# A change to a kernel

A Trainium2 kernel in Tile. Each change is traced through the code before it is run; then its result is given, and at the end why.

## The inputs

The reference program's inputs, by name, type and shape:

~~~text
L0_attn_a_x: float32 [8, 256, 128]
L0_attn_a_Mq: float32 [128, 512]
L0_attn_a_Mk: float32 [128, 512]
L0_attn_a_Mv: float32 [128, 128]
L0_attn_b_wq: float32 [128, 128]
L0_attn_b_w_down: float32 [128, 64]
L0_attn_b_wk_up: float32 [64, 128]
L0_attn_b_wv_up: float32 [64, 128]
L0_attn_b_wo: float32 [128, 128]
L0_ffn_w_gate: float32 [128, 8]
L0_ffn_b_gate: float32 [8]
L0_ffn_W1: float32 [8, 128, 512]
L0_ffn_b1: float32 [8, 512]
L0_ffn_W2: float32 [8, 512, 128]
L0_ffn_b2: float32 [8, 128]
~~~

## The kernel

This version passes the check below. Parts that the changes do not touch are left out, as marked.

~~~python
from contextlib import ExitStack
import concourse.bass as bass
import concourse.tile as tile
from concourse import mybir
from concourse.bass import ts
from concourse.masks import make_identity
from concourse._compat import with_exitstack
F32 = mybir.dt.float32
I32 = mybir.dt.int32
BF16 = mybir.dt.bfloat16
AF = mybir.ActivationFunctionType
ALU = mybir.AluOpType
AX = mybir.AxisListType
P = 128
EPS = 1e-5
PAGE = 32
ROPE_THETA = 10000.0
@with_exitstack
def kernel_body(
    ctx: ExitStack,
    tc: tile.TileContext,
    x: bass.AP,
# ... lines 23 to 41 left out
):
    nc = tc.nc
    B, T, D = x.shape
    E, _, FF = W1.shape
    L = w_down.shape[1]
    KS = 64
    HA = Mq.shape[1] // KS
    NT = 4
    NG = B * T // (NT * P)
    NM = FF // P
    TH = B * T // 2
    NTH = TH // P
    CAP = 192
    NS = E * CAP // P
    const = ctx.enter_context(tc.tile_pool(name="const", bufs=1))
    xp = ctx.enter_context(tc.tile_pool(name="xp", bufs=7))
    ln = ctx.enter_context(tc.tile_pool(name="ln", bufs=2))
    big = ctx.enter_context(tc.tile_pool(name="big", bufs=2))
    mid = ctx.enter_context(tc.tile_pool(name="mid", bufs=2))
    sm = ctx.enter_context(tc.tile_pool(name="sm", bufs=4))
    PSUM = bass.MemoryType.PSUM
    pm = ctx.enter_context(tc.tile_pool(name="pm", bufs=3, space=PSUM))
    ps = ctx.enter_context(tc.tile_pool(name="ps", bufs=2, space=PSUM))
    po = ctx.enter_context(tc.tile_pool(name="po", bufs=1, space=PSUM))
    hbm = ctx.enter_context(tc.tile_pool(name="hbm", bufs=1, space=bass.MemoryType.DRAM))
    def misc(name):
        return pm.tile([P, 512], F32, tag="m", name=name)
    def accum(name):
        return po.tile([P, 512], F32, tag="o", name=name)
    def expert(name):
        return pm.tile([P, 512], F32, tag="m", name=name)
    def two_banks(name):
        return ps.tile([P, 2, 512], F32, tag="s", name=name)
    def new_x(name):
        return xp.tile([P, NT, D], F32, tag="x", name=name)
    x_rows = x.rearrange("b t d -> (b t) d")
    xs = [new_x(f"x_in{g}") for g in range(NG)]
    def load_x(g):
        nc.sync.dma_start(
            xs[g], x_rows[ts(g, NT * P), :].rearrange("(n p) d -> p n d", p=P)
        )
    def const_tile(shape, name, src, eng=None):
        t = const.tile(shape, F32, tag=name, name=name)
        (eng or nc.sync).dma_start(t, src)
        return t
# ... lines 87 to 92 left out
    wg_sb = const_tile([D, E], "wg_sb", w_gate)
    bg_sb = const_tile([P, E], "bg_sb", b_gate.partition_broadcast(P))
    b1_rows = const_tile([E * NM, P], "b1_rows", b1.rearrange("e (m p) -> (e m) p", p=P))
    b2_rows = const_tile([E, D], "b2_rows", b2)
    W1_sb = const.tile([D, E, FF], F32, tag="W1_sb", name="W1_sb")
    W2_sb = const.tile([P, E, NM, D], F32, tag="W2_sb", name="W2_sb")
# ... lines 99 to 110 left out
    b2x = const.tile([P, NS // 3, 3, D], F32, tag="b2x", name="b2x")
    b2_pairs = b2.rearrange("(p two) d -> two p d", two=2)
    nc.sync.dma_start(b2x[:, :, 0, :], b2_pairs[0].partition_broadcast(P))
    nc.sync.dma_start(b2x[0:64, :, 1, :], b2_pairs[0].partition_broadcast(64))
    nc.sync.dma_start(b2x[64:P, :, 1, :], b2_pairs[1].partition_broadcast(64))
    nc.sync.dma_start(b2x[:, :, 2, :], b2_pairs[1].partition_broadcast(P))
    ident = const.tile([P, P], F32, tag="ident", name="ident")
    make_identity(nc, ident)
    ones = const.tile([P, P], F32, tag="ones", name="ones")
    nc.gpsimd.memset(ones, 1.0)
    earlier = const.tile([P, P], F32, tag="earlier", name="earlier")
    nc.gpsimd.affine_select(
        earlier, ones, [[1, P]], ALU.is_gt, 0.0, base=0, channel_multiplier=-1
    )
    zeros = mid.tile([P, 4 * D], F32, tag="u3", name="zeros", bufs=1)
    nc.gpsimd.memset(zeros, 0.0)
    over = const.tile([P, 1], F32, tag="over", name="over")
    nc.gpsimd.memset(over, 0.0)
    neg_half = const.tile([P, NT], F32, tag="neg_half", name="neg_half")
    nc.gpsimd.memset(neg_half, -0.5)
    section = [col[:, r : r + 1] for r in range(4)]
    even_v, odd_v = col[:, 4:5], col[:, 5:6]
    first = col[:, 6:14]
    region = const.tile([P, E], F32, tag="region", name="region")
    nc.vector.tensor_scalar(region, first, -float(TH), float(TH * E), ALU.mult, ALU.add)
    base = const.tile([P, E], F32, tag="base", name="base")
    nc.vector.tensor_scalar(base, first, -float(CAP), float(CAP * E), ALU.mult, ALU.add)
    b1T = const.tile([P, E * NM], F32, tag="b1T", name="b1T")
    b2T = const.tile([P, E], F32, tag="b2T", name="b2T")
    pb = misc("pb")
    nc.tensor.transpose(pb[:, 0 : E * NM], b1_rows, ident[: E * NM, : E * NM])
    nc.tensor.transpose(pb[:, 64 : 64 + E], b2_rows, ident[:E, :E])
    nc.scalar.copy(b1T, pb[:, 0 : E * NM])
    nc.scalar.copy(b2T, pb[:, 64 : 64 + E])
    extra = const.tile([P, 2, 4, T], BF16, tag="extra", name="extra")
    eighth = page[:, 0, T - 1 : T]
    behind = [section[(r + 1) % 4] for r in range(4)]
    mask_q = mid.tile([P, T], F32, tag="u1", name="mask_q", bufs=1)
    mask_k = mid.tile([P, T], F32, tag="u2", name="mask_k", bufs=1)
    nc.vector.scalar_tensor_tensor(
        mask_q, page[:, 0, :], eighth, page[:, 0, :], ALU.mult, ALU.subtract
    )
    nc.vector.tensor_scalar(mask_q, mask_q, -1.0, None, ALU.mult)
# ... lines 154 to 157 left out
    sum_w = const.tile([P, 4, 32], F32, tag="sum_w", name="sum_w")
# ... lines 159 to 161 left out
    vz = [const.tile([P, NT, 4, D], F32, tag=f"vz{k}", name=f"vz{k}") for k in range(2)]
    for k in range(2):
        nc.gpsimd.memset(vz[k], 0.0)
    top = [const.tile([P, 2, P], F32, tag=f"top{b}", name=f"top{b}") for b in range(2)]
    for b in range(2):
        nc.gpsimd.memset(top[b], 0.0)
    def layernorm_T(xt, name, h=None):
        mv = sm.tile([P, NT, 2], F32, tag="mv", name=f"mv_{name}")
        for i in range(NT):
            st = sm.tile([P, 6], F32, tag="st", name=f"st_{name}_{i}")
            nc.vector.bn_stats(st, xt[:, i, :])
            nc.vector.bn_aggr(mv[:, i, :], st)
        rstd = sm.tile([P, NT], F32, tag="rstd", name=f"rstd_{name}")
        ve = sm.tile([P, NT], F32, tag="ve", name=f"ve_{name}")
        nc.vector.tensor_scalar(ve, mv[:, :, 1], EPS, None, ALU.add)
        nc.gpsimd.tensor_tensor(rstd, ve, neg_half, ALU.pow)
        if h is None:
            h = ln.tile([P, NT, D], F32, tag="h", name=f"h_{name}", bufs=1)
        pt = misc(f"pt_{name}")
        for i in range(NT):
            nc.vector.tensor_scalar(
                h[:, i, :], xt[:, i, :], mv[:, i, 0:1], rstd[:, i : i + 1],
                ALU.subtract, ALU.mult,
            )
            nc.tensor.transpose(pt[:, ts(i, P)], h[:, i, :], ident)
        hT = ln.tile([P, NT * P], F32, tag="hT", name=f"hT_{name}")
        nc.scalar.copy(hT, pt)
        return hT
    def add_transposed(xt, yT, name):
        pt = misc(f"pt_{name}")
        for i in range(NT):
            nc.tensor.transpose(pt[:, ts(i, P)], yT[:, ts(i, P)], ident)
        xn = new_x(f"x_{name}")
        nc.vector.tensor_add(
            xn.rearrange("p n d -> p (n d)"), xt.rearrange("p n d -> p (n d)"), pt
        )
        return xn
    def attn_a(g, xt):
        n = f"a{g}"
        hT = layernorm_T(xt, n)
        qT = big.tile([P, HA, HA, 32], F32, tag="q8", name=f"qT_{n}")
        kT = big.tile([P, HA, HA, 32], F32, tag="k8", name=f"kT_{n}")
        for j0 in range(0, HA, 2):
            for w_sb, dst in ((Mq_sb, qT), (Mk_sb, kT)):
# ... lines 206 to 217 left out
                if dst is qT:
                    nc.scalar.mul(dv, src, 1.0 / KS ** 0.5)
                else:
                    nc.vector.tensor_copy(dv, src)
        pv = misc(f"pv_{n}")
        for i in range(NT):
            nc.tensor.matmul(
                pv[:, ts(i, P)], lhsT=hT[:, ts(i, P)], rhs=Mv_sb, start=True, stop=True
            )
        v = mid.tile([P, NT, 2, 4, 16], F32, tag="u1", name=f"v_{n}", bufs=1)
        nc.scalar.copy(v.rearrange("p n c i d -> p (n c i d)"), pv)
        vs = mid.tile([P, 2, NT, 4, 16], F32, tag="u2", name=f"vs_{n}", bufs=1)
        for j in range(4):
            for i in range(4):
                nc.gpsimd.tensor_copy(
                    vs[ts(i, 32), :, :, j, :].rearrange("p c n d -> p n c d"),
                    v[ts(j, 32), :, :, i, :],
                )
        vs_b = vs.rearrange("p c (b n) j d -> p b c (n j d)", b=2)
        HH = HA // 2
        pav = [None]
        def scores(h):
            S = two_banks(f"S_{n}_{h}")
# ... lines 241 to 249 left out
            nmax = sm.tile([P, 2, 2], F32, tag="nmax", name=f"nmax_{n}_{h}")
# ... lines 251 to 253 left out
            ex = mid.tile([P, 2, 2, T], F32, tag="ex", name=f"ex_{n}_{h}", bufs=4)
            den = sm.tile([P, 2, 2], F32, tag="den", name=f"den_{n}_{h}")
# ... lines 256 to 261 left out
            rden = sm.tile([P, 2, 2], F32, tag="rden", name=f"rden_{n}_{h}")
            nc.vector.reciprocal(rden, den)
            vh = mid.tile([P, 2, 2, P], F32, tag="vh", name=f"vh_{n}_{h}")
            nc.gpsimd.tensor_tensor(
                vh, vs_b, rden.unsqueeze(3).to_broadcast([P, 2, 2, P]), ALU.mult
            )
            return ex, vh
        yT = mid.tile([P, 2, T], F32, tag="yT", name=f"yT_{n}", bufs=2)
        def values(h, ex, vh):
            if h % HH == 0:
                pav[0] = accum(f"pav_{n}_{h}").rearrange(
                    "p (b h j t) -> p b h j t", b=2, h=HH, j=2
                )
            for b in range(2):
                for c in range(2):
                    for q in range(4):
                        nc.tensor.matmul(
                            pav[0][ts(q, 32), b, h % HH, :, :],
                            lhsT=vh[:, b, c, ts(q, 32)],
                            rhs=ex[:, b, c, ts(q, 64)],
                            start=(c == 0),
                            stop=(c == 1),
                        )
            if h % HH == HH - 1:
                yv = yT[:, :, ts(h // HH, HH * 32)].rearrange("p b (h t) -> p b h t", t=32)
                tmp = mid.tile([P, 2, HH, 32], F32, tag="rden", name=f"ytmp_{n}_{h}", bufs=1)
                nc.vector.tensor_scalar(tmp, pav[0][:, :, :, 0, :], even_v, None, ALU.mult)
                nc.vector.scalar_tensor_tensor(
                    yv, pav[0][:, :, :, 1, :], odd_v, tmp, ALU.mult, ALU.add
                )
# ... lines 292 to 300 left out
    def ffn_dense(g, xt, n):
        n = f"{n}{g}"
        hT = layernorm_T(xt, n)
        pg = misc(f"pg_{n}")
# ... lines 305 to 308 left out
        def small(name):
            return sm.tile([P, NT, E], F32, tag=name, name=f"{name}_{n}", bufs=2)
        def row(name):
            return sm.tile([P, NT], F32, tag=name, name=f"{name}_{n}", bufs=2)
        def wide(t):
            return t.unsqueeze(2).to_broadcast([P, NT, E])
        def over_tiles(t):
            return t.unsqueeze(1).to_broadcast([P, NT, E])
        lg, d, eq, sc, ex, wt = (small(s) for s in ("lg", "d", "eq", "sc", "gex", "wt"))
        mx, m2, den, pr = (row(s) for s in ("mx", "m2", "gden", "pr"))
# ... lines 319 to 327 left out
        nc.vector.tensor_tensor(eq, sc, wide(m2), ALU.is_equal)
        nc.vector.tensor_reduce(den, ex, AX.X, ALU.add)
        nc.vector.reciprocal(pr, den)
        nc.vector.tensor_tensor(wt, eq, wide(pr), ALU.mult)
        pw = misc(f"pw_{n}")
        for i in range(NT):
            nc.tensor.transpose(pw[:E, ts(i, P)], wt[:, i, :], ident)
        wT = sm.tile([E, NT * P], F32, tag="wT", name=f"wT_{n}", bufs=1)
        nc.scalar.copy(wT, pw[:E, :])
        def hidden(e):
            h1 = big.tile([P, NM, NT * P], F32, tag="q8", name=f"h1_{n}_{e}")
            for m in range(NM):
                H = expert(f"H_{n}_{e}_{m}")
                bias = b1T[:, e * NM + m : e * NM + m + 1]
                nc.tensor.matmul(
                    H, lhsT=W1_sb[:, e, ts(m, P)], rhs=hT, start=True, stop=True
                )
                if m % 2 == 0:
                    nc.scalar.activation(h1[:, m, :], H, AF.Relu, bias=bias)
                else:
                    nc.vector.tensor_scalar(h1[:, m, :], H, bias, 0.0, ALU.add, ALU.max)
            return h1
        acc = mid.tile([P, NT * P], F32, tag="u1", name=f"acc_{n}", bufs=1)
        def project(e, h1):
            pw = misc(f"pwb_{n}_{e}")
            nc.tensor.matmul(pw, lhsT=sel[:, e, :], rhs=wT, start=True, stop=True)
            wb = mid.tile([P, NT * P], F32, tag="u2", name=f"wb_{n}_{e}", bufs=1)
            nc.scalar.copy(wb, pw)
            py = expert(f"py_{n}_{e}")
            for m in range(NM):
                nc.tensor.matmul(
                    py, lhsT=W2_sb[:, e, m, :], rhs=h1[:, m, :],
                    start=(m == 0), stop=(m == NM - 1),
                )
            dst = acc if e == 0 else mid.tile([P, NT * P], F32, tag="vh", name=f"part_{n}_{e}")
            nc.vector.scalar_tensor_tensor(dst, py, b2T[:, e : e + 1], wb, ALU.add, ALU.mult)
            if e:
                nc.gpsimd.tensor_add(acc, acc, dst)
        pending = None
        for e in range(E):
# ... lines 368 to 370 left out
            pending = now
            yield
        project(*pending)
        return add_transposed(xt, acc, n)
    to_expert = [hbm.tile([E, TH, D], F32, tag=f"tx{b}", name=f"tx{b}") for b in range(2)]
    of_expert = [hbm.tile([E * CAP, D], F32, tag=f"ox{b}", name=f"ox{b}") for b in range(2)]
    for b in range(2):
        for e in range(E):
            nc.gpsimd.dma_start(
                to_expert[b][e, 0:CAP, :].rearrange("(p n) d -> p (n d)", p=48),
                zeros[0:48, :],
            )
    def by_tile(buf):
        pairs = buf.rearrange("(p two) c d -> two p c d", two=2)
        def rows(two, lo, hi):
            return pairs[two, :, lo:hi, :].rearrange("p c d -> c p d")
        return (
            (rows(0, 0, P), slice(0, P), 0),
            (rows(0, P, CAP), slice(0, 64), 1),
            (rows(1, 0, 64), slice(64, P), 1),
            (rows(1, 64, CAP), slice(0, P), 2),
        )
    def ffn(half, xt, n):
        n = f"{n}{half}"
        hs = []
        pg = misc(f"pg_{n}")
        for k in range(2):
            h = ln.tile([P, NT, D], F32, tag="hf", name=f"hf_{n}_{k}", bufs=2)
            hT = layernorm_T(xt[k], f"{n}_{k}", h)
            hs.append(h)
            for i in range(NT):
                nc.tensor.matmul(
                    pg[:, ts(k * NT + i, E)], lhsT=hT[:, ts(i, P)], rhs=wg_sb,
                    start=True, stop=True,
                )
            yield
        def small(name):
            return sm.tile([P, NTH, E], F32, tag=f"r{name}", name=f"{name}_{n}", bufs=2)
        def row(name, dt=F32):
            return sm.tile([P, NTH], dt, tag=f"r{name}", name=f"{name}_{n}", bufs=2)
        def wide(t):
            return t.unsqueeze(2).to_broadcast([P, NTH, E])
        def over_tiles(t):
            return t.unsqueeze(1).to_broadcast([P, NTH, E])
        lg, d, eq, sc, ex, rk = (small(s) for s in ("lg", "d", "eq", "sc", "gex", "rk"))
        mx, m2, den, pr, ps_ = (row(s) for s in ("mx", "m2", "gden", "pr", "pos"))
        nc.vector.tensor_tensor(
            lg, pg[:, : NTH * E].rearrange("p (n e) -> p n e", e=E), over_tiles(bg_sb), ALU.add
        )
        nc.vector.tensor_reduce(mx, lg, AX.X, ALU.max)
        nc.vector.tensor_tensor(eq, lg, wide(mx), ALU.is_equal)
        nc.vector.tensor_tensor(sc, eq, over_tiles(first), ALU.mult)
        nc.vector.tensor_reduce(m2, sc, AX.X, ALU.max)
        nc.vector.tensor_tensor(eq, sc, wide(m2), ALU.is_equal)
        before = misc(f"before_{n}")
        nc.tensor.matmul(
            before[:, : NTH * E], lhsT=earlier, rhs=eq.rearrange("p n e -> p (n e)"),
            start=True, stop=False,
        )
        for i in range(NTH - 1):
            nc.tensor.matmul(
                before[:, (i + 1) * E : NTH * E],
                lhsT=ones,
                rhs=eq[:, i : i + 1, :].to_broadcast([P, NTH - 1 - i, E]),
                start=False,
                stop=(i == NTH - 2),
            )
        nc.vector.tensor_tensor(
            rk, before[:, : NTH * E].rearrange("p (n e) -> p n e", e=E), over_tiles(region),
            ALU.add,
        )
        nc.vector.tensor_tensor(rk, rk, eq, ALU.mult)
        nc.vector.tensor_reduce(ps_, rk, AX.X, ALU.add)
        pos = row("posi", I32)
        nc.vector.tensor_scalar(pos, ps_, float(E * TH - 1), None, ALU.min)
        puts = []
        for i in range(NTH):
            put = nc.gpsimd.indirect_dma_start(
                out=to_expert[half].rearrange("e c d -> (e c) d"),
                out_offset=bass.IndirectOffsetOnAxis(ap=pos[:, i : i + 1], axis=0),
                in_=hs[i // NT][:, i % NT, :],
                in_offset=None,
            )
            for other in puts:
                tc.declare_no_dep(put.ins, other.ins, reason="rows of their own")
            puts.append(put)
        yield
        nc.vector.tensor_tensor(d, lg, wide(mx), ALU.subtract)
        nc.scalar.activation(ex, d, AF.Exp)
        nc.vector.tensor_reduce(den, ex, AX.X, ALU.add)
        nc.vector.reciprocal(pr, den)
        before3 = before[:, : NTH * E].rearrange("p (n e) -> p n e", e=E)
        nc.vector.tensor_tensor(rk, before3, eq, ALU.mult)
        nc.vector.tensor_reduce(mx, rk, AX.X, ALU.max)
        nc.vector.tensor_tensor(rk, before3, over_tiles(base), ALU.add)
        nc.vector.tensor_tensor(rk, rk, eq, ALU.mult)
        nc.vector.tensor_reduce(ps_, rk, AX.X, ALU.add)
        pos2 = row("posi2", I32)
        nc.vector.tensor_scalar(pos2, ps_, float(E * CAP - 1), None, ALU.min)
        most = sm.tile([P, 1], F32, tag="most", name=f"most_{n}")
        nc.vector.tensor_reduce(most, mx, AX.X, ALU.max)
        nc.vector.tensor_tensor(over, over, most, ALU.max)
        rows = ln.tile([P, NS // 3, 3, D], F32, tag="rows", name=f"rows_{n}", bufs=2)
        for src, parts, place in by_tile(to_expert[half]):
            nc.sync.dma_start(rows[parts, :, place, :], src)
        yield
        rT = ln.tile([P, NS * P], F32, tag="rT", name=f"rT_{n}", bufs=1)
        flat = rows.rearrange("p a b d -> p (a b) d")
        for q in range(NS // 4):
            pt = misc(f"prt_{n}_{q}")
            for i in range(4):
                nc.tensor.transpose(pt[:, ts(i, P)], flat[:, 4 * q + i, :], ident)
            nc.any.tensor_copy(rT[:, ts(q, 512)], pt)
            yield
        def hidden(e):
            h1 = big.tile([P, NM, CAP], F32, tag="h1r", name=f"h1_{n}_{e}", bufs=3)
            for m2_ in range(NM // 2):
                H = expert(f"H_{n}_{e}_{m2_}")
                for j in range(2):
                    m = 2 * m2_ + j
                    nc.tensor.matmul(
                        H[:, ts(j, CAP)], lhsT=W1_sb[:, e, ts(m, P)],
                        rhs=rT[:, ts(e, CAP)], start=True, stop=True,
                    )
                for j in range(2):
                    m = 2 * m2_ + j
                    bias = b1T[:, e * NM + m : e * NM + m + 1]
                    if m2_ == 0:
                        nc.scalar.activation(h1[:, m, :], H[:, ts(j, CAP)], AF.Relu, bias=bias)
                    else:
                        nc.vector.tensor_scalar(
                            h1[:, m, :], H[:, ts(j, CAP)], bias, 0.0, ALU.add, ALU.max
                        )
            return h1
        ys = ln.tile([P, NS // 3, 3, D], F32, tag="rows", name=f"ys_{n}", bufs=2)
        def project(p, h1s):
            py = expert(f"py_{n}_{p}")
            for two, cols, place in ((0, slice(0, P), 0), (1, slice(64, CAP), 2)):
                for m in range(NM):
                    nc.tensor.matmul(
                        py[:, ts(place, D)], lhsT=h1s[two][:, m, cols],
                        rhs=W2_sb[:, 2 * p + two, m, :],
                        start=(m == 0), stop=(m == NM - 1),
                    )
            for m in range(NM):
                for two, cols in ((0, slice(P, CAP)), (1, slice(0, 64))):
                    nc.tensor.matmul(
                        py[ts(two, 64), ts(1, D)], lhsT=h1s[two][:, m, cols],
                        rhs=W2_sb[:, 2 * p + two, m, :],
                        start=(m == 0), stop=(m == NM - 1),
                    )
            nc.vector.tensor_tensor(
                ys[:, p, :, :], py[:, : 3 * D].rearrange("p (b d) -> p b d", b=3),
                b2x[:, p, :, :], ALU.add,
            )
        pending = None
        for p in range(E // 2):
            h1s = []
            for two in range(2):
                h1s.append(hidden(2 * p + two))
                if pending and two == 0:
                    project(*pending)
                yield
            pending = (p, h1s)
        project(*pending)
        nc.sync.dma_start(
            of_expert[half].rearrange("(t p) d -> p t d", p=P), ys.rearrange("p a b d -> p (a b) d")
        )
        yield
        yg = ln.tile([P, NTH, D], F32, tag="yg", name=f"yg_{n}", bufs=1)
        out_x = [new_x(f"x_{n}_{k}") for k in range(2)]
        for i in range(NTH):
            nc.gpsimd.indirect_dma_start(
                out=yg[:, i, :],
                out_offset=None,
                in_=of_expert[half],
                in_offset=bass.IndirectOffsetOnAxis(ap=pos2[:, i : i + 1], axis=0),
            )
            nc.vector.scalar_tensor_tensor(
                out_x[i // NT][:, i % NT, :], yg[:, i, :], pr[:, i : i + 1],
                xt[i // NT][:, i % NT, :], ALU.mult, ALU.add,
            )
        return out_x
    DH = 8
    def project_b(g, xt):
        n = f"b{g}"
        hT = layernorm_T(xt, n)
        def projected(name, lhs, rhs):
            p = misc(f"p{name}_{n}")
            for i in range(NT):
                nc.tensor.matmul(
                    p[:, ts(i, P)], lhsT=lhs[:, ts(i, P)], rhs=rhs, start=True, stop=True
                )
            return p
        def rotated(p, w, name):
            t1 = mid.tile([P, 2, 2 * D], F32, tag="u1", name=f"rt1_{name}_{n}", bufs=1)
            t2 = mid.tile([P, 2, D, 2], F32, tag="u2", name=f"rt2_{name}_{n}", bufs=1)
            nc.vector.tensor_tensor(
                t1, p.rearrange("p (b c) -> p b c", b=2),
                rope[:, 2 * w : 2 * w + 1, :].to_broadcast([P, 2, 2 * D]), ALU.mult,
            )
            p2 = p.rearrange("p (b c y) -> p b c y", b=2, y=2)
            s2 = rope[:, 2 * w + 1, :].rearrange("p (c y) -> p c y", y=2)
            for y in range(2):
                nc.vector.tensor_tensor(
                    t2[:, :, :, y], p2[:, :, :, 1 - y],
                    s2[:, :, y].unsqueeze(1).to_broadcast([P, 2, D]), ALU.mult,
                )
            rt = mid.tile([P, NT, D], F32, tag="u3", name=f"rt_{name}_{n}", bufs=1)
            nc.gpsimd.tensor_add(
                rt.rearrange("p n d -> p (n d)"),
                t1.rearrange("p b c -> p (b c)"),
                t2.rearrange("p b c y -> p (b c y)"),
            )
            pt = misc(f"prt_{name}_{n}")
            for i in range(NT):
                nc.tensor.transpose(pt[:, ts(i, P)], rt[:, i, :], ident)
            xT = big.tile([P, 4, 2, T], F32, tag=("q8", "k8")[w], name=f"{name}T_{n}")
            for r in range(4):
                nc.vector.scalar_tensor_tensor(
                    xT[:, r, :, :], pt.rearrange("p (b t) -> p b t", b=2), section[r],
                    extra[:, w, r : r + 1, :].to_broadcast([P, 2, T]), ALU.mult, ALU.add,
                )
            return xT
        qT = rotated(projected("q", hT, wq_sb), 0, "q")
        pl = misc(f"pl_{n}")
        nc.tensor.matmul(pl[:L, :], lhsT=wd_sb, rhs=hT, start=True, stop=True)
        latT = mid.tile([L, NT * P], F32, tag="vh", name=f"latT_{n}")
        nc.scalar.copy(latT, pl[:L, :])
        kT = rotated(projected("k", latT, wk_sb), 1, "k")
        pv = projected("v", latT, wv_sb).rearrange(
            "p (n g r d) -> p n g r d", n=NT, r=4, d=DH
        )
        for r in range(4):
            nc.scalar.copy(
                vz[g % 2][:, :, r, :].rearrange("p n (g r d) -> p n g r d", r=4, d=DH)[
                    :, :, :, r, :
                ],
                pv[:, :, :, r, :],
            )
        yT = mid.tile([P, 2, T], F32, tag="yT", name=f"yT_{n}", bufs=2)
        return qT, kT, vz[g % 2], yT
    def attn_b(groups, xts):
        n = f"b{groups[0]}"
        parts = [None] * len(groups)
        entries = [(k, b) for k in range(len(groups)) for b in range(2)]
        def largest(at, r, gp):
            (k, b), S = entries[at], two_banks(f"S_{n}_{at}_{r}_{gp}")
            qT, kT = parts[k][:2]
# ... lines 620 to 639 left out
        def exps(at, q2, r, gp, got):
# ... lines 641 to 654 left out
            def after():
                ex = mid.tile(
                    [P, 2, 3 * P], F32, tag="ex", name=f"bex_{n}_{at}_{r}_{gp}", bufs=4
                )
                nc.scalar.activation(ex, S[:, :, 0 : 3 * P], AF.Exp)
                got[gp] = ex
            return product, after
        def side_by_side(*pairs):
            for wide in (True, False):
                for gg in range(2):
                    for product, _ in pairs:
                        product(gg, wide)
            for _, after in pairs:
                after()
        def lowered(at):
# ... lines 670 to 674 left out
            q2 = big.tile([P, 4, T], F32, tag="q2", name=f"q2_{n}_{at}", bufs=1)
# ... lines 676 to 679 left out
            return q2
        def values(at, acc, r, exs):
            k, b = entries[at]
            vk = parts[k][2]
            for to0 in (0, T):
                for c, to, of in ((0, slice(to0, to0 + T), slice(0, T)),
                                  (1, slice(to0 + P, to0 + T), slice(T, 3 * P))):
                    for gg in range(4):
                        lhsT = sum_w[:, r, :] if to0 else vk[:, 2 * b + c, r, ts(gg, 32)]
                        nc.tensor.matmul(
                            acc[ts(gg, 32), to], lhsT=lhsT, rhs=exs[gg // 2][:, gg % 2, of],
                            start=(r == 0 and to0 == 0 and c == 0),
                            stop=(r == 3 and to0 == T and c == 1),
                            skip_group_check=True,
                        )
        def finish(at, acc):
            k, b = entries[at]
            rden = mid.tile([P, T], F32, tag="rden", name=f"rden_{n}_{at}", bufs=1)
            nc.vector.reciprocal(rden, acc[:, T : 2 * T])
            nc.vector.tensor_tensor(parts[k][3][:, b, :], acc[:, 0:T], rden, ALU.mult)
# ... lines 700 to 711 left out
        parts[0] = project_b(groups[0], xts[0])
        yield
        for r in range(4):
            side_by_side(*(largest(0, r, gp) for gp in range(2)))
            yield
        out_x = []
        for at, (k, b) in enumerate(entries):
            q2 = lowered(at)
            if b == 0 and k + 1 < len(groups):
                parts[k + 1] = project_b(groups[k + 1], xts[k + 1])
                yield
            acc = accum(f"acc_{n}_{at}")
            pending = None
            for r in range(4):
                got = [None, None]
                if at + 1 < len(entries):
                    for gp in range(2):
                        side_by_side(
# ... lines 730 to 743 left out
    out_rows = out.rearrange("b t d -> (b t) d")
    def store(g):
        nc.sync.dma_start(
            out_rows[ts(g, NT * P), :].rearrange("(n p) d -> p n d", p=P), xs[g]
        )
    def together(*stages):
        running = [[0.0, 1.0 / n, gs, gen] for gs, n, gen in stages]
        while running:
            stage = min(running, key=lambda r: r[0])
            stage[0] += stage[1]
            try:
                next(stage[3])
            except StopIteration as done:
                got = done.value if isinstance(done.value, list) else [done.value]
                for g, t in zip(stage[2], got):
                    xs[g] = t
                running.remove(stage)
    def chain(*gens):
        got = []
        for gen in gens:
            got.append((yield from gen))
        return got
    def halves(k):
        return [2 * k, 2 * k + 1]
    def a_of(k):
        return (halves(k), 18, chain(*(attn_a(g, xs[g]) for g in halves(k))))
    def b_of(k):
        return (halves(k), 44, attn_b(halves(k), [xs[g] for g in halves(k)]))
    def f_of(k, n):
        return (halves(k), 17, ffn(k, [xs[g] for g in halves(k)], n))
    together(a_of(0))
    together(a_of(1), f_of(0, "f"))
    together(b_of(0), f_of(1, "f"))
    together(b_of(1), f_of(0, "e"))
    for g in halves(0):
        store(g)
    together(f_of(1, "e"))
    for g in halves(1):
        store(g)
    pov = misc("pov")
    nc.tensor.transpose(pov[0:1, 0:P], over, ident)
    most = sm.tile([1, 1], F32, tag="most1", name="most1")
    nc.vector.tensor_reduce(most, pov[0:1, 0:P], AX.X, ALU.max)
    flag = sm.tile([1, 1], I32, tag="flag", name="flag")
    nc.vector.tensor_scalar(flag, most, CAP - 0.5, None, ALU.is_gt)
    many = nc.values_load(flag[0:1, 0:1], min_val=0, max_val=1)
    with tc.If(many != 0):
        xs[:] = [new_x(f"x_again{g}") for g in range(NG)]
        sel = ln.tile([E, E, P], F32, tag="yg", name="sel", bufs=1)
        nc.sync.dma_start(sel, c_sel)
        for g in range(NG):
            load_x(g)
        for g in range(NG):
            together(([g], 1, attn_a(g, xs[g])))
            together(([g], 1, ffn_dense(g, xs[g], "F")))
            together(([g], 1, attn_b([g], [xs[g]])))
            together(([g], 1, ffn_dense(g, xs[g], "E")))
            store(g)
_INS = [
# ... lines 803 to 806 left out
_OUTS = [((8, 256, 128), "float32")]
def _constants():
    import numpy as np
    T, D, HB, E = 256, 128, 16, 8
    DH = D // HB
# ... lines 812 to 814 left out
    c = np.tile(np.repeat(cos, 2, axis=1), (1, HB))
    s = np.tile(np.stack([-sin, sin], axis=-1).reshape(T, DH), (1, HB))
# ... lines 817 to 830 left out
    sel = np.repeat(np.eye(E)[:, :, None], P, axis=2)
# ... lines 832 to 835 left out
def kernel(**inputs):
# ... lines 837 to 844 left out
    for name, a in {**given, **_constants()}.items():
        arrays[f"in_{name}_dram"] = a
        args.append(nc.dram_tensor(f"in_{name}_dram", a.shape, _mybir.dt.from_np(a.dtype), kind="ExternalInput").ap())
    for i, (shape, dtype) in enumerate(_OUTS):
        dt = _mybir.dt.from_np(_np.dtype(dtype))
        args.append(nc.dram_tensor(f"out_{i}_dram", shape, dt, kind="ExternalOutput").ap())
# ... lines 851 to 853 left out
    got = tuple(r.results[0][f"out_{i}_dram"] for i in range(len(_OUTS)))
    return got[0]
~~~

## The check

Each version is built for the chip and then run in the instruction-level simulator with its race detector on. The run must end, and the outputs must be finite and agree with the reference within bounds. A version can fail by a data race, a semaphore race, a deadlock, NaN or inf, wrong values, a read of memory that it has not written, or a refusal by the build. The simulator fills memory that was never written with NaN and refuses most reads of bytes that still belong to an earlier tile. Tile gives a tile its slot at its first write; tiles of one tag take their slots in the order in which the code first writes them, while other ready work may be reordered; a deadlock over slots is found when the kernel is built. The race detector takes semaphore waits and drains, with what follows from them, as order. Queue order serves between TensorE's matmuls and transposes, except in the row-tile case below; on another engine it does not order a compute instruction's write after an earlier compute instruction's read, whatever the distance. It also counts as data races, when nothing orders them, two engines on one PSUM bank and 32-partition quadrant, reads included; two matmuls from different row tiles of one tiling mode into one bank and quadrant; and two Pool instructions in which different Q7 cores both read or both write the same 16 partitions, the cores being counted from each operand's start partition. A wait on an engine's compute instruction covers its earlier compute instructions. Most reads of SBUF or PSUM bytes last written under another tensor's name are refused, padding included.

## Change 1, to the kernel above

~~~diff
--- before.py
+++ after.py
@@ -49,25 +49,23 @@
     NT = 4
     NG = B * T // (NT * P)
     NM = FF // P
-    TH = B * T // 2
-    NTH = TH // P
-    CAP = 192
-    NS = E * CAP // P
+    TG = NT * P
+    CAP = P
     const = ctx.enter_context(tc.tile_pool(name="const", bufs=1))
-    xp = ctx.enter_context(tc.tile_pool(name="xp", bufs=7))
+    xp = ctx.enter_context(tc.tile_pool(name="xp", bufs=8))
     ln = ctx.enter_context(tc.tile_pool(name="ln", bufs=2))
     big = ctx.enter_context(tc.tile_pool(name="big", bufs=2))
     mid = ctx.enter_context(tc.tile_pool(name="mid", bufs=2))
     sm = ctx.enter_context(tc.tile_pool(name="sm", bufs=4))
     PSUM = bass.MemoryType.PSUM
-    pm = ctx.enter_context(tc.tile_pool(name="pm", bufs=3, space=PSUM))
+    pm = ctx.enter_context(tc.tile_pool(name="pm", bufs=2, space=PSUM))
     ps = ctx.enter_context(tc.tile_pool(name="ps", bufs=2, space=PSUM))
     po = ctx.enter_context(tc.tile_pool(name="po", bufs=1, space=PSUM))
     hbm = ctx.enter_context(tc.tile_pool(name="hbm", bufs=1, space=bass.MemoryType.DRAM))
     def misc(name):
         return pm.tile([P, 512], F32, tag="m", name=name)
-    def accum(name):
-        return po.tile([P, 512], F32, tag="o", name=name)
+    def accum(name, tag):
+        return po.tile([P, 512], F32, tag=tag, name=name)
     def expert(name):
         return pm.tile([P, 512], F32, tag="m", name=name)
     def two_banks(name):
@@ -108,12 +106,8 @@
     wo_sb = const_tile([D, D], "wo_sb", wo)
     rope = const_tile([P, 4, 2 * D], "rope", c_rope)
     page = const_tile([P, 2, T], "page", c_page)
-    b2x = const.tile([P, NS // 3, 3, D], F32, tag="b2x", name="b2x")
-    b2_pairs = b2.rearrange("(p two) d -> two p d", two=2)
-    nc.sync.dma_start(b2x[:, :, 0, :], b2_pairs[0].partition_broadcast(P))
-    nc.sync.dma_start(b2x[0:64, :, 1, :], b2_pairs[0].partition_broadcast(64))
-    nc.sync.dma_start(b2x[64:P, :, 1, :], b2_pairs[1].partition_broadcast(64))
-    nc.sync.dma_start(b2x[:, :, 2, :], b2_pairs[1].partition_broadcast(P))
+    b2x = const.tile([P, E, D], F32, tag="b2x", name="b2x")
+    nc.sync.dma_start(b2x, b2.partition_broadcast(P))
     ident = const.tile([P, P], F32, tag="ident", name="ident")
     make_identity(nc, ident)
     ones = const.tile([P, P], F32, tag="ones", name="ones")
@@ -122,7 +116,7 @@
     nc.gpsimd.affine_select(
         earlier, ones, [[1, P]], ALU.is_gt, 0.0, base=0, channel_multiplier=-1
     )
-    zeros = mid.tile([P, 4 * D], F32, tag="u3", name="zeros", bufs=1)
+    zeros = mid.tile([P, D], F32, tag="u3", name="zeros", bufs=1)
     nc.gpsimd.memset(zeros, 0.0)
     over = const.tile([P, 1], F32, tag="over", name="over")
     nc.gpsimd.memset(over, 0.0)
@@ -132,16 +126,18 @@
     even_v, odd_v = col[:, 4:5], col[:, 5:6]
     first = col[:, 6:14]
     region = const.tile([P, E], F32, tag="region", name="region")
-    nc.vector.tensor_scalar(region, first, -float(TH), float(TH * E), ALU.mult, ALU.add)
+    nc.vector.tensor_scalar(region, first, -float(TG), float(TG * E), ALU.mult, ALU.add)
     base = const.tile([P, E], F32, tag="base", name="base")
     nc.vector.tensor_scalar(base, first, -float(CAP), float(CAP * E), ALU.mult, ALU.add)
     b1T = const.tile([P, E * NM], F32, tag="b1T", name="b1T")
     b2T = const.tile([P, E], F32, tag="b2T", name="b2T")
+    nb1T = const.tile([P, E * NM], F32, tag="nb1T", name="nb1T")
     pb = misc("pb")
     nc.tensor.transpose(pb[:, 0 : E * NM], b1_rows, ident[: E * NM, : E * NM])
     nc.tensor.transpose(pb[:, 64 : 64 + E], b2_rows, ident[:E, :E])
     nc.scalar.copy(b1T, pb[:, 0 : E * NM])
     nc.scalar.copy(b2T, pb[:, 64 : 64 + E])
+    nc.vector.tensor_scalar(nb1T, b1T, -1.0, None, ALU.mult)
     extra = const.tile([P, 2, 4, T], BF16, tag="extra", name="extra")
     eighth = page[:, 0, T - 1 : T]
     behind = [section[(r + 1) % 4] for r in range(4)]
@@ -269,7 +265,7 @@
         yT = mid.tile([P, 2, T], F32, tag="yT", name=f"yT_{n}", bufs=2)
         def values(h, ex, vh):
             if h % HH == 0:
-                pav[0] = accum(f"pav_{n}_{h}").rearrange(
+                pav[0] = accum(f"pav_{n}_{h}", "oa").rearrange(
                     "p (b h j t) -> p b h j t", b=2, h=HH, j=2
                 )
             for b in range(2):
@@ -372,50 +368,51 @@
             yield
         project(*pending)
         return add_transposed(xt, acc, n)
-    to_expert = [hbm.tile([E, TH, D], F32, tag=f"tx{b}", name=f"tx{b}") for b in range(2)]
+    to_expert = [hbm.tile([E, TG, D], F32, tag=f"tx{b}", name=f"tx{b}") for b in range(2)]
     of_expert = [hbm.tile([E * CAP, D], F32, tag=f"ox{b}", name=f"ox{b}") for b in range(2)]
     for b in range(2):
-        for e in range(E):
-            nc.gpsimd.dma_start(
-                to_expert[b][e, 0:CAP, :].rearrange("(p n) d -> p (n d)", p=48),
-                zeros[0:48, :],
-            )
-    def by_tile(buf):
-        pairs = buf.rearrange("(p two) c d -> two p c d", two=2)
-        def rows(two, lo, hi):
-            return pairs[two, :, lo:hi, :].rearrange("p c d -> c p d")
-        return (
-            (rows(0, 0, P), slice(0, P), 0),
-            (rows(0, P, CAP), slice(0, 64), 1),
-            (rows(1, 0, 64), slice(64, P), 1),
-            (rows(1, 64, CAP), slice(0, P), 2),
+        nc.sync.dma_start(
+            to_expert[b][:, 0:CAP, :].rearrange("e c d -> c e d"),
+            zeros.unsqueeze(1).to_broadcast([P, E, D]),
         )
-    def ffn(half, xt, n):
-        n = f"{n}{half}"
-        hs = []
+    def on_vector(e):
+        return e % 2 == 1
+    def second_biases():
+        for k in range(E // 4):
+            pc = misc(f"pc_{k}")
+            for i in range(4):
+                e = 4 * k + i
+                for m in range(NM):
+                    c = e * NM + m
+                    nc.tensor.matmul(
+                        pc[:, ts(i, D)], lhsT=b1T[:, c : c + 1].to_broadcast([P, P]),
+                        rhs=W2_sb[:, e, m, :], start=(m == 0), stop=(m == NM - 1),
+                    )
+                if on_vector(e):
+                    nc.vector.tensor_tensor(
+                        b2x[:, e, :], b2x[:, e, :], pc[:, ts(i, D)], ALU.add
+                    )
+    def ffn(g, xt, n):
+        n = f"{n}{g}"
+        h = ln.tile([P, NT, D], F32, tag="hf", name=f"hf_{n}", bufs=2)
+        hT = layernorm_T(xt, n, h)
         pg = misc(f"pg_{n}")
-        for k in range(2):
-            h = ln.tile([P, NT, D], F32, tag="hf", name=f"hf_{n}_{k}", bufs=2)
-            hT = layernorm_T(xt[k], f"{n}_{k}", h)
-            hs.append(h)
-            for i in range(NT):
-                nc.tensor.matmul(
-                    pg[:, ts(k * NT + i, E)], lhsT=hT[:, ts(i, P)], rhs=wg_sb,
-                    start=True, stop=True,
-                )
-            yield
+        for i in range(NT):
+            nc.tensor.matmul(
+                pg[:, ts(i, E)], lhsT=hT[:, ts(i, P)], rhs=wg_sb, start=True, stop=True
+            )
         def small(name):
-            return sm.tile([P, NTH, E], F32, tag=f"r{name}", name=f"{name}_{n}", bufs=2)
+            return sm.tile([P, NT, E], F32, tag=f"r{name}", name=f"{name}_{n}", bufs=2)
         def row(name, dt=F32):
-            return sm.tile([P, NTH], dt, tag=f"r{name}", name=f"{name}_{n}", bufs=2)
+            return sm.tile([P, NT], dt, tag=f"r{name}", name=f"{name}_{n}", bufs=2)
         def wide(t):
-            return t.unsqueeze(2).to_broadcast([P, NTH, E])
+            return t.unsqueeze(2).to_broadcast([P, NT, E])
         def over_tiles(t):
-            return t.unsqueeze(1).to_broadcast([P, NTH, E])
+            return t.unsqueeze(1).to_broadcast([P, NT, E])
         lg, d, eq, sc, ex, rk = (small(s) for s in ("lg", "d", "eq", "sc", "gex", "rk"))
         mx, m2, den, pr, ps_ = (row(s) for s in ("mx", "m2", "gden", "pr", "pos"))
         nc.vector.tensor_tensor(
-            lg, pg[:, : NTH * E].rearrange("p (n e) -> p n e", e=E), over_tiles(bg_sb), ALU.add
+            lg, pg[:, : NT * E].rearrange("p (n e) -> p n e", e=E), over_tiles(bg_sb), ALU.add
         )
         nc.vector.tensor_reduce(mx, lg, AX.X, ALU.max)
         nc.vector.tensor_tensor(eq, lg, wide(mx), ALU.is_equal)
@@ -424,45 +421,49 @@
         nc.vector.tensor_tensor(eq, sc, wide(m2), ALU.is_equal)
         before = misc(f"before_{n}")
         nc.tensor.matmul(
-            before[:, : NTH * E], lhsT=earlier, rhs=eq.rearrange("p n e -> p (n e)"),
+            before[:, : NT * E], lhsT=earlier, rhs=eq.rearrange("p n e -> p (n e)"),
             start=True, stop=False,
         )
-        for i in range(NTH - 1):
+        for i in range(NT - 1):
             nc.tensor.matmul(
-                before[:, (i + 1) * E : NTH * E],
+                before[:, (i + 1) * E : NT * E],
                 lhsT=ones,
-                rhs=eq[:, i : i + 1, :].to_broadcast([P, NTH - 1 - i, E]),
+                rhs=eq[:, i : i + 1, :].to_broadcast([P, NT - 1 - i, E]),
                 start=False,
-                stop=(i == NTH - 2),
-            )
-        nc.vector.tensor_tensor(
-            rk, before[:, : NTH * E].rearrange("p (n e) -> p n e", e=E), over_tiles(region),
-            ALU.add,
-        )
+                stop=(i == NT - 2),
+            )
+        rank = small("rank")
+        nc.vector.tensor_copy(rank, before[:, : NT * E].rearrange("p (n e) -> p n e", e=E))
+        nc.vector.tensor_tensor(rk, rank, over_tiles(region), ALU.add)
         nc.vector.tensor_tensor(rk, rk, eq, ALU.mult)
         nc.vector.tensor_reduce(ps_, rk, AX.X, ALU.add)
         pos = row("posi", I32)
-        nc.vector.tensor_scalar(pos, ps_, float(E * TH - 1), None, ALU.min)
+        nc.vector.tensor_scalar(pos, ps_, float(E * TG - 1), None, ALU.min)
         puts = []
-        for i in range(NTH):
+        for i in range(NT):
             put = nc.gpsimd.indirect_dma_start(
-                out=to_expert[half].rearrange("e c d -> (e c) d"),
+                out=to_expert[g % 2].rearrange("e c d -> (e c) d"),
                 out_offset=bass.IndirectOffsetOnAxis(ap=pos[:, i : i + 1], axis=0),
-                in_=hs[i // NT][:, i % NT, :],
+                in_=h[:, i, :],
                 in_offset=None,
             )
             for other in puts:
                 tc.declare_no_dep(put.ins, other.ins, reason="rows of their own")
             puts.append(put)
+        rows = ln.tile([P, E, D], F32, tag="rows", name=f"rows_{n}", bufs=2)
+        for k in range(2):
+            half = slice(k * E // 2, (k + 1) * E // 2)
+            nc.sync.dma_start(
+                rows[:, half, :], to_expert[g % 2][half, 0:CAP, :].rearrange("e c d -> c e d")
+            )
         yield
         nc.vector.tensor_tensor(d, lg, wide(mx), ALU.subtract)
         nc.scalar.activation(ex, d, AF.Exp)
         nc.vector.tensor_reduce(den, ex, AX.X, ALU.add)
         nc.vector.reciprocal(pr, den)
-        before3 = before[:, : NTH * E].rearrange("p (n e) -> p n e", e=E)
-        nc.vector.tensor_tensor(rk, before3, eq, ALU.mult)
+        nc.vector.tensor_tensor(rk, rank, eq, ALU.mult)
         nc.vector.tensor_reduce(mx, rk, AX.X, ALU.max)
-        nc.vector.tensor_tensor(rk, before3, over_tiles(base), ALU.add)
+        nc.vector.tensor_tensor(rk, rank, over_tiles(base), ALU.add)
         nc.vector.tensor_tensor(rk, rk, eq, ALU.mult)
         nc.vector.tensor_reduce(ps_, rk, AX.X, ALU.add)
         pos2 = row("posi2", I32)
@@ -470,87 +471,81 @@
         most = sm.tile([P, 1], F32, tag="most", name=f"most_{n}")
         nc.vector.tensor_reduce(most, mx, AX.X, ALU.max)
         nc.vector.tensor_tensor(over, over, most, ALU.max)
-        rows = ln.tile([P, NS // 3, 3, D], F32, tag="rows", name=f"rows_{n}", bufs=2)
-        for src, parts, place in by_tile(to_expert[half]):
-            nc.sync.dma_start(rows[parts, :, place, :], src)
         yield
-        rT = ln.tile([P, NS * P], F32, tag="rT", name=f"rT_{n}", bufs=1)
-        flat = rows.rearrange("p a b d -> p (a b) d")
-        for q in range(NS // 4):
-            pt = misc(f"prt_{n}_{q}")
+        rT = ln.tile([P, E * CAP], F32, tag="rT", name=f"rT_{n}", bufs=1)
+        ys = ln.tile([P, E, D], F32, tag="ys", name=f"ys_{n}", bufs=1)
+        def turned(k):
+            pt = misc(f"prt_{n}_{k}")
             for i in range(4):
-                nc.tensor.transpose(pt[:, ts(i, P)], flat[:, 4 * q + i, :], ident)
-            nc.any.tensor_copy(rT[:, ts(q, 512)], pt)
-            yield
+                nc.tensor.transpose(pt[:, ts(i, P)], rows[:, 4 * k + i, :], ident)
+            nc.any.tensor_copy(rT[:, ts(k, 512)], pt)
         def hidden(e):
-            h1 = big.tile([P, NM, CAP], F32, tag="h1r", name=f"h1_{n}_{e}", bufs=3)
-            for m2_ in range(NM // 2):
-                H = expert(f"H_{n}_{e}_{m2_}")
-                for j in range(2):
-                    m = 2 * m2_ + j
-                    nc.tensor.matmul(
-                        H[:, ts(j, CAP)], lhsT=W1_sb[:, e, ts(m, P)],
-                        rhs=rT[:, ts(e, CAP)], start=True, stop=True,
-                    )
-                for j in range(2):
-                    m = 2 * m2_ + j
-                    bias = b1T[:, e * NM + m : e * NM + m + 1]
-                    if m2_ == 0:
-                        nc.scalar.activation(h1[:, m, :], H[:, ts(j, CAP)], AF.Relu, bias=bias)
-                    else:
-                        nc.vector.tensor_scalar(
-                            h1[:, m, :], H[:, ts(j, CAP)], bias, 0.0, ALU.add, ALU.max
-                        )
+            h1 = big.tile([P, NM, CAP], F32, tag="h1r", name=f"h1_{n}_{e}", bufs=4)
+            H = expert(f"H_{n}_{e}")
+            for m in range(NM):
+                nc.tensor.matmul(
+                    H[:, ts(m, CAP)], lhsT=W1_sb[:, e, ts(m, P)],
+                    rhs=rT[:, ts(e, CAP)], start=True, stop=True,
+                )
+            if on_vector(e):
+                nc.vector.tensor_tensor(
+                    h1, H.rearrange("p (m c) -> p m c", m=NM),
+                    nb1T[:, ts(e, NM)].unsqueeze(2).to_broadcast([P, NM, CAP]), ALU.max,
+                )
+            else:
+                for m in range(NM):
+                    c = e * NM + m
+                    nc.scalar.activation(
+                        h1[:, m, :], H[:, ts(m, CAP)], AF.Relu, bias=b1T[:, c : c + 1]
+                    )
             return h1
-        ys = ln.tile([P, NS // 3, 3, D], F32, tag="rows", name=f"ys_{n}", bufs=2)
         def project(p, h1s):
             py = expert(f"py_{n}_{p}")
-            for two, cols, place in ((0, slice(0, P), 0), (1, slice(64, CAP), 2)):
+            for two in range(2):
                 for m in range(NM):
                     nc.tensor.matmul(
-                        py[:, ts(place, D)], lhsT=h1s[two][:, m, cols],
+                        py[:, ts(two, D)], lhsT=h1s[two][:, m, :],
                         rhs=W2_sb[:, 2 * p + two, m, :],
                         start=(m == 0), stop=(m == NM - 1),
                     )
-            for m in range(NM):
-                for two, cols in ((0, slice(P, CAP)), (1, slice(0, 64))):
-                    nc.tensor.matmul(
-                        py[ts(two, 64), ts(1, D)], lhsT=h1s[two][:, m, cols],
-                        rhs=W2_sb[:, 2 * p + two, m, :],
-                        start=(m == 0), stop=(m == NM - 1),
-                    )
+            pair = slice(2 * p, 2 * p + 2)
             nc.vector.tensor_tensor(
-                ys[:, p, :, :], py[:, : 3 * D].rearrange("p (b d) -> p b d", b=3),
-                b2x[:, p, :, :], ALU.add,
-            )
+                ys[:, pair, :], py[:, : 2 * D].rearrange("p (b d) -> p b d", b=2),
+                b2x[:, pair, :], ALU.add,
+            )
+            if p % 2:
+                half = slice(2 * p - 2, 2 * p + 2)
+                nc.sync.dma_start(
+                    of_expert[g % 2].rearrange("(e p) d -> p e d", p=P)[:, half, :],
+                    ys[:, half, :],
+                )
+        turned(0)
         pending = None
         for p in range(E // 2):
             h1s = []
             for two in range(2):
                 h1s.append(hidden(2 * p + two))
+                if p == 0 and two == 0:
+                    turned(1)
                 if pending and two == 0:
                     project(*pending)
                 yield
             pending = (p, h1s)
         project(*pending)
-        nc.sync.dma_start(
-            of_expert[half].rearrange("(t p) d -> p t d", p=P), ys.rearrange("p a b d -> p (a b) d")
-        )
         yield
-        yg = ln.tile([P, NTH, D], F32, tag="yg", name=f"yg_{n}", bufs=1)
-        out_x = [new_x(f"x_{n}_{k}") for k in range(2)]
-        for i in range(NTH):
+        yg = ln.tile([P, NT, D], F32, tag="yg", name=f"yg_{n}", bufs=1)
+        xn = new_x(f"x_{n}")
+        for i in range(NT):
             nc.gpsimd.indirect_dma_start(
                 out=yg[:, i, :],
                 out_offset=None,
-                in_=of_expert[half],
+                in_=of_expert[g % 2],
                 in_offset=bass.IndirectOffsetOnAxis(ap=pos2[:, i : i + 1], axis=0),
             )
             nc.vector.scalar_tensor_tensor(
-                out_x[i // NT][:, i % NT, :], yg[:, i, :], pr[:, i : i + 1],
-                xt[i // NT][:, i % NT, :], ALU.mult, ALU.add,
-            )
-        return out_x
+                xn[:, i, :], yg[:, i, :], pr[:, i : i + 1], xt[:, i, :], ALU.mult, ALU.add
+            )
+        return xn
     DH = 8
     def project_b(g, xt):
         n = f"b{g}"
@@ -720,7 +715,7 @@
             if b == 0 and k + 1 < len(groups):
                 parts[k + 1] = project_b(groups[k + 1], xts[k + 1])
                 yield
-            acc = accum(f"acc_{n}_{at}")
+            acc = accum(f"acc_{n}_{at}", "ob")
             pending = None
             for r in range(4):
                 got = [None, None]
@@ -758,28 +753,27 @@
                 for g, t in zip(stage[2], got):
                     xs[g] = t
                 running.remove(stage)
-    def chain(*gens):
-        got = []
-        for gen in gens:
-            got.append((yield from gen))
-        return got
-    def halves(k):
-        return [2 * k, 2 * k + 1]
-    def a_of(k):
-        return (halves(k), 18, chain(*(attn_a(g, xs[g]) for g in halves(k))))
-    def b_of(k):
-        return (halves(k), 44, attn_b(halves(k), [xs[g] for g in halves(k)]))
-    def f_of(k, n):
-        return (halves(k), 17, ffn(k, [xs[g] for g in halves(k)], n))
-    together(a_of(0))
-    together(a_of(1), f_of(0, "f"))
-    together(b_of(0), f_of(1, "f"))
-    together(b_of(1), f_of(0, "e"))
-    for g in halves(0):
-        store(g)
-    together(f_of(1, "e"))
-    for g in halves(1):
-        store(g)
+    def a_of(g):
+        return ([g], 8, attn_a(g, xs[g]))
+    def b_of(g):
+        return ([g], 21, attn_b([g], [xs[g]]))
+    def f_of(g, n):
+        return ([g], 11, ffn(g, xs[g], n))
+    for step in range(NG + 3):
+        stages = []
+        if 0 <= step - 2 < NG:
+            stages.append(b_of(step - 2))
+        if step < NG:
+            stages.append(a_of(step))
+        if 0 <= step - 1 < NG:
+            stages.append(f_of(step - 1, "f"))
+        if step - 3 >= 0:
+            stages.append(f_of(step - 3, "e"))
+        together(*stages)
+        if step == 0:
+            second_biases()
+        if step - 3 >= 0:
+            store(step - 3)
     pov = misc("pov")
     nc.tensor.transpose(pov[0:1, 0:P], over, ident)
     most = sm.tile([1, 1], F32, tag="most1", name="most1")
~~~

### Trace

1. The diff, hunk by hunk.
 - Constants: `TH`, `NTH`, `NS` go; `TG = NT * P` = 512; `CAP` 192 to 128; `xp` 7 to 8 slots; `pm` 3 to 2 banks; `accum` takes a tag.
 - `b2x` becomes `[P, E, D]`, loaded by one broadcast DMA; `zeros` becomes `[P, D]`.
 - `region` and `base` use 512 and 128; `nb1T` = -`b1T` is new.
 - `accum` tags: "oa" in `attn_a`, "ob" in `attn_b`.
 - DRAM: `to_expert` `[E, 512, D]` and `of_expert` `[1024, D]`, two each, picked by `g % 2`; zero fill by one sync DMA per buffer.
 - `second_biases` is new: matmuls into tag "m", adds into odd experts of `b2x`.
 - `ffn` handles one group of 512 tokens: `rank` copied out of PSUM, the `rows` loads moved before the first yield, `rT` of 1024 columns (1 slot), `ys` under its own tag (1 slot), `h1r` 4 slots, two stores per group.
 - The driver becomes a pipeline over `step`, with up to four stages together.

2. PSUM space: "m" 2 banks, "s" 2 × 2 = 4, "oa" and "ob" 1 each: 8 of 8 banks. SBUF: `xp` grows 2 KiB and `ys` is 4 KiB, while two `rows` shrink 12 to 8 KiB, `rT` 6 to 4, `yg` 4 to 2, `b2x` 6 to 4, `h1r` 9 to 8. The net is a decrease.

3. Is the bias identity right? For odd `e`, `h1 = max(H, -b)`, which is relu(H + b) - b. The missing term is the sum over f of b[f]·W2[f, d]. `second_biases` multiplies `b1T[:, c : c + 1].to_broadcast([P, P])` by `W2_sb[:, e, m, :]` and accumulates over `m`, so every partition of `pc[:, ts(i, D)]` holds that sum, added to `b2x[:, e, :]`. Even experts keep the plain bias on ScalarE and the plain `b2x`. The algebra agrees. The vector instruction has one PSUM input, `H`, and one SBUF input, which the Trainium skill's PSUM page permits.

4. Could start flags collide? In `pc` and `py` the column groups are issued one after another, each finishing before the next starts. A later start clears bits, not data, by the PSUM page, and finished sums need no bits. `H` has single-matmul groups in four 128-column pieces: 512 columns, with `NM` = 4. `before` starts once over all 32 columns and then only adds. Closed.

5. Who writes `to_expert` before `rows` reads it? The DMA from `zeros.unsqueeze(1).to_broadcast([P, E, D])` covers rows 0 to 127 of all eight experts, exactly the range `0:CAP` that is read. The indirect writes reach at most `E * TG - 1` = 4095. Overflow past rank 127 stays inside an expert's 512 rows and raises `over` against `CAP - 0.5`. Closed.

6. Slots of "x": step 3 holds four old tiles and makes four new, for b(1), a(3), f(2), e(0). Eight slots fit that.

7. Which two `ffn` generators now run together? At step 0 only a(0); at step 1 a(1), f(0); at step 2 b(0), a(2), f(1). At step 3 the list is b(1), a(3), f(2) and e(0): `f_of(step - 1, "f")` with `f_of(step - 3, "e")`. At step 4 it is f(3) and e(1). The former driver never had two `ffn` generators in one `together`.

8. How do they interleave? Both have increment 1/11, and `min` takes the earlier list entry on a tie. So they alternate: f segment 1, e segment 1, f segment 2, e segment 2, and so on. Segments 1 and 2 end at the two routing yields. Segment 3 runs `turned(0)`, `hidden(0)`, `turned(1)`; segments 4 to 10 run `hidden(1)` to `hidden(7)`; segment 11 runs the last `project`; segment 12 gathers.

9. Tags with two slots: "hf", "rows" and the routing tiles hold one tile for f and one for e. Segments 1 and 2 therefore find slots. The DRAM put and the `rows` loads of one generator lie in one segment, so the other's put into the same `tx0` follows them in code and is ordered as a write after a read.

10. Now `rT`, with `bufs=1`. f segment 3 first writes `rT_f2` by `nc.any.tensor_copy(rT[:, ts(k, 512)], pt)`. e segment 3 then writes `rT_e0`, under the same tag. That copy needs the slot released, which depends on every reader of `rT_f2`: `rhs=rT[:, ts(e, CAP)]` up to `hidden(7)` in f segment 10, still later in the code. Could the scheduler simply move f's hidden work ahead?

11. Tag "m" decides that. Around that point its tiles are first written in this code order (tiles of a and b may lie between): `prt_f2_0`, `H_f2_0`, `prt_f2_1`, then `prt_e0_0`, `H_e0_0`, `prt_e0_1`, then `H_f2_1` of f segment 4, and later `H_f2_7`. The first write of `H_e0_0` is a matmul with `rhs=rT[:, ts(0, CAP)]` of e, so it needs the copy into `rT_e0`. Tiles of one tag are first written in code order, so `H_f2_1` cannot take its slot ahead of `H_e0_0`.

12. Closing the circle: the copy into `rT_e0` waits for the release of `rT_f2`; that waits for the matmuls into `H_f2_1` to `H_f2_7`; those wait for `H_e0_0` to be first written; that waits for the copy into `rT_e0`. Meanwhile `prt_e0_0` sits in one of the two "m" slots, since its reader is the blocked copy. Moving other ready work does not break the cycle, and neither would a third bank, because the order in the tag is what holds it.

13. Does `ys` add to this? It also has `bufs=1`: `ys_f2` is first written in f segment 5 and last read by the store of segment 11, while `ys_e0` wants the slot in e segment 5. `py_f2_1` of f segment 7 comes after `py_e0_0` in tag "m", and the vector add that empties `py_e0_0` needs the `ys` slot. That is further pressure from the same interleaving.

14. `of_expert[g % 2]` raises a separate question: groups 2 and 0 share `ox0`. In code f stores its halves in segments 7 and 11, e stores over the same rows in its own 7 and 11, and f gathers in segment 12. `pos2` of f(2) would then fetch rows of e(0): finite, wrong values. Dependencies follow code order, so no wait would restore f's rows. This shows only if the kernel gets as far as running.

15. The remaining left-out parts (`attn_a`, `attn_b`, `exps`, `largest`) do not bear on `rT` or on `H`.

16. Ranking: the slot cycle through `rT` and "m" holds on every schedule and is met when the kernel is built; the overwritten `ox0` would be met only in the run. The forecast is a deadlock over slots found at the build, with wrong values as the second possibility.

Verdict before the run: it deadlocks (chance of passing: 3 in 100).

### Result

The version deadlocked.

~~~text
DeadlockException: Deadlock detected!
Tile rT_e0_2821 (needed by I-2828, BassInstAnyTensorCopy from kernel.py::481) is waiting for a slot of tag 'rT' of pool 'ln' (bufs=1); all of that tag's slots are held by rT_f2_2797.
If the tiles on a line above must be live at the same time, raise bufs= for their tag or give some of them another tag.
  line 845, in kernel: with _tile.TileContext(nc) as tc:
~~~

## Trying a fix

Steps 10 to 12 found it: `rT_e0_2821`, needed by I-2828 at line 481, waits for the one 'rT' slot, held by `rT_f2_2797`. The repair must end the alternation; chaining both `ffn` runs in one stage also settles `ys` and `ox0` of steps 13 and 14.

~~~diff
--- before.py
+++ after.py
@@ -758,6 +758,12 @@
     def b_of(g):
         return ([g], 21, attn_b([g], [xs[g]]))
-    def f_of(g, n):
-        return ([g], 11, ffn(g, xs[g], n))
+    def chain(*gens):
+        got = []
+        for gen in gens:
+            got.append((yield from gen))
+        return got
+    def f_of(runs):
+        gens = [ffn(g, xs[g], n) for g, n in runs]
+        return ([g for g, _ in runs], 11 * len(runs), chain(*gens))
     for step in range(NG + 3):
         stages = []
@@ -766,8 +772,11 @@
         if step < NG:
             stages.append(a_of(step))
+        runs = []
         if 0 <= step - 1 < NG:
-            stages.append(f_of(step - 1, "f"))
+            runs.append((step - 1, "f"))
         if step - 3 >= 0:
-            stages.append(f_of(step - 3, "e"))
+            runs.append((step - 3, "e"))
+        if runs:
+            stages.append(f_of(runs))
         together(*stages)
         if step == 0:
~~~

All of f now precedes e in code, so the readers of `rT`, the `ys` stores and the gather from `ox0` come before e reuses them. No tile grows. The order of a against b stays as it was, and f shares little with them beyond tag "m", `hT` and small tiles. The remaining risk is a second fault in left-out lines, or a race or wrong value that the build failure hid. Chance of passing: 77 in 100.

The patched version passed the check.

The run confirms that the version builds and passes with one slot each for `rT` and `ys`; it was not run on a chip. The patch removes the cycle: f's last reads of its `rT` now come in code before e's first write under that tag, and f's gather comes before e's stores. The sentence that the repair must end the alternation is too strong: more slots for `rT` and `ys`, with an `of_expert` buffer of its own for each run, is another way. It gives up the alternation of the two `ffn` runs at `step` 3 and 4, not the pipeline by groups. No run tested the `ys` cycle or the overwritten `ox0` alone.

## Why change 1 failed

Tiles of one tag are first written in the order in which the code writes them, as the check states. A tag with one slot therefore cannot serve two generators whose segments alternate, when the first one's remaining readers also stand, in a shared tag, behind a first write of the second one that itself needs the slot, as the matmul into `H_e0_0` needs `rT_e0`. The "m" half of the cycle is read from code order; the message shows only the `rT` half.

The passing kernel also had one `rT` slot, but each `together` held at most one `ffn` generator, so f's readers never stood behind e's copy.

On a chip. The build stops while the instructions are being ordered, so no program exists and nothing reaches a chip.

The trace in hindsight. Steps 10 to 12 decided it.

Step 2 is false in "`yg` 4 to 2": `sel`, `[E, E, P]` F32, shares tag "yg" at 4 KiB, so the slot stays 4 KiB. The listed items then sum to +2 +4 -4 -2 -2 -1 = -3 KiB, still a decrease.

Step 14's overwritten `ox0` was not met in a run; by code order it stands in the failing version. The patched version still lets groups 2 and 0 share `ox0`, but there f2's gather comes before e0's stores in code, and Tile orders those writes after that read.

To carry over. When a driver change interleaves two instances of one generator, check every tag that has fewer slots than the two instances keep live across a yield, here those with `bufs=1`. Ask whether the first instance's remaining readers wait, through another shared tag, for a write or a release of the second that needs the same slot. Check DRAM buffers picked by the same index too.
